# A change to a kernel

A Trainium2 kernel in Tile for eight cores. Each change is traced through the code before it is run; then its result is given, and at the end why.

## The inputs

From the reference program:

~~~python
kernel_name = 'mk_adj_ffn_d1_adj_r2_bdda69'
~~~

The reference program's inputs, by name, type and shape, before any split over the cores:

~~~text
x: bfloat16 [8192, 128]
adj: bfloat16 [8192, 8192]
L0_gnn_gcn_w: bfloat16 [128, 128]
L0_gnn_gcn_b: bfloat16 [128]
L0_gnn_ln_g: bfloat16 [128]
L0_gnn_ln_b: bfloat16 [128]
L0_gnn_w_in: bfloat16 [128, 512]
L0_gnn_conv_w: bfloat16 [256, 4]
L0_gnn_conv_b: bfloat16 [256]
L0_gnn_w_xp: bfloat16 [256, 40]
L0_gnn_w_dt: bfloat16 [8, 256]
L0_gnn_b_dt: bfloat16 [256]
L0_gnn_A_log: bfloat16 [256, 16]
L0_gnn_D_skip: bfloat16 [256]
L0_gnn_w_out: bfloat16 [256, 128]
L0_ffn_W_ih: bfloat16 [512, 128]
L0_ffn_W_hh: bfloat16 [512, 128]
L0_ffn_b_ih: bfloat16 [512]
L0_ffn_b_hh: bfloat16 [512]
L0_ffn_W_lin: bfloat16 [2, 128]
L0_ffn_b_lin: bfloat16 [2]
L0_ffn_fw_att: bfloat16 [1, 128]
L0_ffn_bw_att: bfloat16 [1, 128]
~~~

## The kernel

This version passes the check below. Lines that stand in the diff are not repeated here, as marked.

~~~python
import numpy as np
import concourse.bass as bass
from concourse import masks, mybir
A = mybir.ActivationFunctionType
O = mybir.AluOpType
BF = mybir.dt.bfloat16
F32 = mybir.dt.float32
G8 = [list(range(8))]
# ... lines 9 to 16 stand in the diff
    def __init__(self, tc, ins, outs):
        self.tc, self.nc, self.ins, self.out = tc, tc.nc, ins, outs[0]
    def load_x(self, wp):
        nc = self.nc
# ... lines 21 to 36 stand in the diff
        f = lambda k: ins["L0_ffn_" + k]
        def get(q, name, shape, src, dtype=BF):
            t = wp.tile(shape, dtype, name=name)
            q.dma_start(out=t[:] if len(src.shape) == len(shape) else t[:].rearrange("p a b -> p (a b)"), in_=src)
            return t
        sy, po = nc.sync, nc.gpsimd
# ... lines 43 to 50 stand in the diff
        sy.dma_start(out=R[2:4], in_=g("D_skip").rearrange("(m p) -> m p", p=P))
        sy.dma_start(out=R[4:5], in_=f("fw_att")[:, :])
        sy.dma_start(out=R[5:6], in_=f("bw_att")[:, :])
        sy.dma_start(out=R[6:8], in_=f("W_lin")[:, :])
        flat = g("A_log").rearrange("c n -> (c n)")
        for m in range(2):
            sy.dma_start(
                out=R[8 + 2 * m : 10 + 2 * m],
                in_=flat[bass.ds(self.pid * 256 + m * 2048, 256)].rearrange("(h l) -> h l", h=2),
            )
        self.w_in = get(sy, "w_in", [P, 512], g("w_in")[:, :])
        self.cw = get(
            sy, "cw", [P, 256, 4], g("conv_w")[:, :].rearrange("c k -> (c k)").unsqueeze(0).to_broadcast([P, 1024])
        )
        self.w_xp = get(po, "w_xp", [P, 2, 40], g("w_xp").rearrange("(m p) k -> p m k", p=P))
        self.w_dt = get(po, "w_dt", [8, 256], g("w_dt")[:, :])
        self.conv_row = get(po, "conv_row", [1, 256], row(g("conv_b")[:]))
        self.dt_row = get(po, "dt_row", [1, 256], row(g("b_dt")[:]))
        oh = np.zeros((32, 4, 8, 16), np.float32)
        for t in range(4):
            for c in range(8):
                oh[8 * t + c, t, c, :] = 1.0
        tab = nc.inline_tensor(oh.reshape(32, 512), name="oh_tab")
        self.oh = get(po, "oh", [32, 4, P], tab[:, :])
        tab = nc.inline_tensor(
            np.ascontiguousarray(oh.reshape(32, 4, 128).transpose(2, 1, 0)).reshape(128, 128), name="ohT_tab"
        )
        self.ohT = get(po, "ohT", [P, 4, 32], tab[:, :])
        self.w_out = get(po, "w_out", [P, 2, P], g("w_out").rearrange("(m p) d -> p m d", p=P))
        self.wih = get(po, "wih", [P, 4, P], f("W_ih").rearrange("(g p) d -> p g d", p=P))
        self.whh = get(po, "whh", [P, 4, P], f("W_hh").rearrange("(g p) d -> p g d", p=P))
        self.lb2 = wp.tile([2, 512], BF, name="lb2")
        po.dma_start(out=self.lb2[0:1], in_=row(f("b_ih")[:]))
        po.dma_start(out=self.lb2[1:2], in_=row(f("b_hh")[:]))
        self.blin = get(po, "blin", [P, 2], row(f("b_lin")[:]).to_broadcast([P, 2]))
        n = np.arange(32)
        before = (n[None, None, :] < (np.arange(4)[None, :] * 8 + np.arange(8)[:, None])[:, :, None]).astype(np.float32)
        tab = nc.inline_tensor(before.reshape(8, 128), name="before_tab")
        self.before = get(po, "before", [P, 4, 32], tab[bass.ds(self.pid, 1), :].to_broadcast([P, P]), F32)
    def prep_vectors(self, wp, pp):
        nc = self.nc
        ps = pp.tile([P, 8, P], BF, name="tp")
        nc.tensor.transpose(ps[:, 0, 0:16], self.rows_in[:], self.ident[0:16, 0:16])
        self.vec = wp.tile([P, 16], F32, name="vec")
        nc.scalar.activation(self.vec[:], ps[:, 0, 0:16], A.Copy)
        place = dict(ln_g=(0, 1), ln_b=(1, 1), D=(2, 2), fw=(4, 1), bw=(5, 1), W0=(6, 1), W1=(7, 1), alog=(8, 4))
        self.v = {k: self.vec[:, a : a + w] for k, (a, w) in place.items()}
    def prep_weights(self, wp, pp):
        nc = self.nc
        w_xp = self.w_xp
        self.wk = wp.tile([P, 4, 256], BF, name="wk")
        nc.vector.tensor_mul(
            self.wk[:],
            self.w_in[:, 0:256].unsqueeze(1).to_broadcast([P, 4, 256]),
            self.cw[:].rearrange("p c k -> p k c"),
        )
        ps = pp.tile([P, 8, P], BF, name="tp")
        for m in range(2):
            nc.tensor.transpose(ps[0:8, m], w_xp[:, m, 0:8], self.ident[:])
# ... lines 110 to 116 stand in the diff
        self.Aneg = wp.tile([P, 4], F32, name="Aneg")
        nc.scalar.activation(self.Aneg[:], self.v["alog"], A.Exp)
        nc.vector.tensor_scalar(self.Aneg[:], self.Aneg[:], -1.0, None, O.mult)
    def prep_lstm(self, wp, pp):
        nc = self.nc
        self.wihT = wp.tile([P, 4, P], BF, name="wihT")
        self.whhT = wp.tile([P, 4, P], BF, name="whhT")
        for src, dst in ((self.wih, self.wihT), (self.whh, self.whhT)):
            ps = pp.tile([P, 8, P], BF, name="tp")
            for k in range(4):
                nc.tensor.transpose(ps[:, k], src[:, GATES[k]], self.ident[:])
            nc.scalar.activation(dst[:], ps[:, 0:4], A.Copy)
        e = nc.gpsimd
        self.ones2 = wp.tile([2, 512], BF, name="ones2")
        e.memset(self.ones2[:], 1.0)
        self.thr = wp.tile([P, 1], F32, name="thr")
        e.tensor_sub(self.thr[:], self.blin[:, 0:1], self.blin[:, 1:2])
        self.fmb = wp.tile([P, 1], F32, name="fmb")
        e.tensor_sub(self.fmb[:], self.v["fw"], self.v["bw"])
        nfw = wp.tile([P, 1], F32, name="nfw")
        e.tensor_scalar(nfw[:], self.v["fw"], -1.0, None, O.mult)
        self.diag = {}
        for key, sc in (("2", 2.0), ("nfw", nfw[:]), ("fmb", self.fmb[:])):
            t = wp.tile([P, P], BF, name="diag" + key)
            e.tensor_scalar(t[:], self.ident[:], sc, None, O.mult)
            self.diag[key] = t
        self.W1c = wp.tile([P, P], BF, name="W1c")
        e.tensor_copy(self.W1c[:], self.v["W1"].to_broadcast([P, P]))
        self.W0c = wp.tile([P, P], BF, name="W0c")
        e.tensor_scalar(self.W0c[:], self.v["W0"].to_broadcast([P, P]), -1.0, None, O.mult)
    def rstd(self, out, var):
        nc = self.nc
        nc.scalar.activation(out, var, A.Ln, bias=self.eps[:])
        nc.scalar.activation(out, out, A.Exp, scale=-0.5)
    def norm_x(self, sp, dst):
        nc, tc = self.nc, self.tc
# ... lines 153 to 170 stand in the diff
            return
        s, j, hf = n // 8, n // 4 % 2, n % 4
        av = self.ins["adj"].rearrange("(s r j p) k -> s j r p k", s=NSEG, r=8, j=2)
        raw = self.pools["adj"].tile([P, 16, P], BF, name="raw")
        self.nc.sync.dma_start(
            out=raw[:].rearrange("p t k -> p (t k)"),
# ... lines 177 to 263 stand in the diff
        zp = pp.tile([P, 512], F32, name="fr")
        for m in range(2):
            nc.tensor.matmul(
                zp[:, m * 256 : m * 256 + 256],
                self.w_in[:, 256 + m * P : 256 + m * P + P],
                hT[:, 4:260],
                start=True,
                stop=True,
            )
        nc.gpsimd.tensor_copy(hT[:, 0:4], edge[:, bass.ds(self.gpid, 1)].rearrange("p o c -> p (o c)"))
        self.last_edge = edge
        yield
        xc = pp.tile([P, 512], F32, name="fr")
        for m in range(2):
            o = xc[:, m * 256 : m * 256 + 256]
# ... lines 279 to 286 stand in the diff
            for k in range(2):
                nc.tensor.matmul(o, self.wc[:, k, m * P : m * P + P], u[:, k], start=k == 0, stop=False)
            nc.tensor.matmul(o, self.dt_row[:, m * P : m * P + P], self.ones_row[:, 0:256], start=False, stop=True)
        bc = pp.tile([P, 512], F32, name="fr")
        for k in range(2):
# ... lines 292 to 301 stand in the diff
        nc.vector.tensor_tensor(dd[:, :, 0], half(sf), half(dp), O.max)
        nc.vector.tensor_mul(dd[:, :, 1], dd[:, :, 0], u[:])
# ... lines 304 to 311 stand in the diff
            for m in range(2):
                n += cc.remote_dma_broadcast_einops(
                    rx[m * 16 : m * 16 + 16], dd[:, m], remote_sem=sem, rearrange="R (S q) v t -> S q v R t"
                )
            n += cc.remote_dma_broadcast_einops(bca[:], bcs[:], remote_sem=sem, repeat="R p t -> S p R t")
            cc.wait_inc(sem, n, acquire=[rx[:], bca[:]])
        for m in range(2):
            nc.vector.scalar_tensor_tensor(
# ... lines 320 to 332 stand in the diff
            rep[key] = sp.tile([P, T], BF, name=key + "rep")
            nc.sync.dma_start(
                out=rep[key][:],
                in_=bca[lo : lo + 16].rearrange("n r t -> n (r t)").unsqueeze(0).to_broadcast([8, 16, T]),
            )
            if key == "B":
                self.load_dtu(s, 0)
        self.reps[s] = (dt, rep)
    def load_dtu(self, s, t):
        rx = self.ready[s][0]
        dtu = self.pools["scan"].tile([P, 2048], BF, name="dtu")
        self.nc.sync.dma_start(
            out=dtu[:],
# ... lines 346 to 394 stand in the diff
                    yp[:, b * 32 : b * 32 + 32], ch[t][:, b * P : b * P + P], self.ohT[:, t], start=t == 0, stop=t == 3
                )
            if b == 7:
# ... lines 398 to 406 stand in the diff
                yT[:].rearrange("p r j c -> p r (j c)"),
                ys[:].rearrange("p r j c -> p r (j c)"),
                remote_sem=sem,
                rearrange="R p S f -> S p R f",
# ... lines 411 to 423 stand in the diff
        y2 = sp.tile([P, 2, 256], BF, name="y2")
        yv = ps[:, 0:4].rearrange("p (m j) t -> p m (j t)", m=2)
        nc.vector.tensor_mul(y2[:], yv, sz[:])
# ... lines 427 to 433 stand in the diff
            xj = x2[:, j * P : j * P + P]
# ... lines 435 to 449 stand in the diff
            for v in range(2):
                nc.tensor.transpose(ps[:, v * 2 + j], both[:, v, j], self.ident[:])
# ... lines 452 to 459 stand in the diff
            cc.wait_inc(sem, n, acquire=[dst])
        yield
    def lstm(self, lp, pp):
        nc, tc = self.nc, self.tc
        G = pp.tile([P, 2, 4, 512], F32, name="G", bufs=1)
        hold = [None, None]
        delta = [None, None]
        bnd = [None, None]
        last_E = [None, None]
        for it in range(NITER):
            E = lp.tile([P, 40, 2], F32, name="E", bufs=2)
            nc.gpsimd.memset(E[:, 0:1], 0.0)
            for hf in range(2):
                two = lambda ap: ap.rearrange("p (s t) -> p s t", s=2)
                for g in range(4):
                    o = two(G[:, hf, g])
                    if it == 0:
                        nc.tensor.matmul(o, self.wihT[:, g], self.xT[:, 2 * hf : 2 * hf + 2, 1], start=True, stop=False)
                        nc.tensor.matmul(
                            G[:, hf, g], self.lb2[:, GATES[g] * P : GATES[g] * P + P], self.ones2[:], start=False, stop=True
                        )
                    else:
                        nc.tensor.matmul(
                            o, self.whhT[:, g], delta[hf][:, :, 0:256], start=False, stop=True, skip_group_check=True
                        )
                io = lp.tile([P, 2, 512], BF, name="io")
                sf = lp.tile([P, 512], F32, name="sf")
                tg = lp.tile([P, 512], BF, name="tg")
                nc.scalar.activation(tg[:], G[:, hf, 3], A.Tanh)
                nc.scalar.activation(io[:], G[:, hf, 0:2], A.Sigmoid)
                nc.scalar.activation(sf[:], G[:, hf, 2], A.Sigmoid)
                nc.vector.tensor_mul(tg[:], tg[:], io[:, 0])
                c = lp.tile([P, 2, 256], F32, name="c")
                for k in range(2):
                    sl = slice(k * 256, k * 256 + 256)
                    init = bnd[hf][:, k, 1:2] if it else 0.0
                    nc.vector.tensor_tensor_scan(c[:, k], sf[:, sl], tg[:, sl], init, O.mult, O.add)
                th = lp.tile([P, 2, 256], BF, name="th")
                nc.scalar.activation(th[:], c[:], A.Tanh)
                H = lp.tile([P, 2, 256], BF, name="H%d" % hf)
                nc.vector.tensor_mul(H[:], th[:], two(io[:, 1]))
                D = lp.tile([P, 2, 257], BF, name="D%d" % hf)
                if it:
                    nc.vector.tensor_sub(D[:, :, 1:257], H[:], hold[hf][:])
                else:
                    nc.vector.tensor_copy(D[:, :, 1:257], H[:])
                hold[hf] = H
                delta[hf] = D
                snd = lp.tile([P, 2, 2], F32, name="snd%d" % hf)
                nc.gpsimd.tensor_copy(snd[:, :, 0:1], H[:, :, 255:256])
                nc.gpsimd.tensor_copy(snd[:, :, 1:2], c[:, :, 255:256])
                dst = E[:, 1 + hf * 16 : 17 + hf * 16].rearrange("p (s r) v -> p s r v", s=2)
                with tc.collective(replica_groups=G8, shared_outs=[dst], sems=1) as cc:
                    (sem,) = cc.sems
                    n = cc.remote_dma_broadcast_einops(dst, snd[:], remote_sem=sem, repeat="R p s v -> S p s R v")
                    cc.wait_inc(sem, n, acquire=[dst])
                old = bnd[hf]
                bnd[hf] = lp.tile([P, 2, 2], F32, name="bnd%d" % hf)
                nc.vector.tensor_copy(
                    bnd[hf][:],
                    E[:, bass.ds(self.vpid + 16 * hf, 16)].rearrange("p (s r) v -> p s r v", s=2)[:, :, 0],
                )
                if it:
                    nc.vector.tensor_sub(D[:, :, 0:1], bnd[hf][:, :, 0:1], old[:, :, 0:1])
                else:
                    nc.vector.tensor_copy(D[:, :, 0:1], bnd[hf][:, :, 0:1])
        self.H = hold
        self.D = delta
    def attention(self, lp, pp):
        nc, tc = self.nc, self.tc
        w = lp.tile([P, 4, 256], BF, name="w", bufs=1)
        inc = lp.tile([P, 4, 256], BF, name="inc", bufs=1)
        tot = lp.tile([P, 4], F32, name="tot", bufs=1)
        one = lp.tile([P, 256], BF, name="one", bufs=1)
        nc.gpsimd.memset(one[:], 1.0)
        for hf in range(2):
            H = self.H[hf]
            ps = pp.tile([P, 2, 256], F32, name="lg", bufs=2)
            nc.tensor.matmul(ps[:], self.W1c[:], H[:], start=True, stop=False)
            nc.tensor.matmul(ps[:], self.W0c[:], H[:], start=False, stop=True)
            nc.vector.scalar_tensor_tensor(w[:, 2 * hf : 2 * hf + 2], ps[:], self.thr[:], H[:], O.is_gt, O.mult)
            for k in range(2):
                s = 2 * hf + k
                nc.vector.tensor_tensor_scan(inc[:, s], one[:], w[:, s], 0.0, O.mult, O.add)
        nc.vector.reduce_sum(tot[:], w[:], axis=mybir.AxisListType.X)
        tots = lp.tile([P, 4, 8], F32, name="tots", bufs=1)
        with tc.collective(replica_groups=G8, shared_outs=[tots[:]], sems=1) as cc:
            (sem,) = cc.sems
            n = cc.remote_dma_broadcast_einops(tots[:], tot[:], remote_sem=sem, repeat="R p s -> S p s R")
            cc.wait_inc(sem, n, acquire=[tots[:]])
        tv = tots[:].rearrange("p s r -> p (s r)")
        m8 = lp.tile([P, 4, 32], F32, name="m8", bufs=1)
        nc.vector.tensor_mul(m8[:], tv.unsqueeze(1).to_broadcast([P, 4, 32]), self.before[:])
        off = lp.tile([P, 4], F32, name="off", bufs=1)
        al = lp.tile([P, 1], F32, name="al", bufs=1)
        nc.vector.reduce_sum(off[:], m8[:], axis=mybir.AxisListType.X)
        nc.vector.reduce_sum(al[:], tv, axis=mybir.AxisListType.X)
        nc.vector.tensor_mul(al[:], al[:], self.v["bw"])
        nc.vector.tensor_scalar(off[:], off[:], self.fmb[:], al[:], O.mult, O.add)
        cb = lp.tile([P, 4, P], BF, name="cb", bufs=1)
        nc.vector.tensor_copy(cb[:], off[:].unsqueeze(2).to_broadcast([P, 4, P]))
        po = pp.tile([P, 4, 2, P], F32, name="po", bufs=1)
        res = lp.tile([P, 4, 2, P], BF, name="res", bufs=1)
        for s in range(4):
            H = self.H[s // 2][:, s % 2]
            for j in range(2):
                for i, (l, r) in enumerate(
                    (
                        (self.xT[:, s, 0], self.ident),
                        (H, self.diag["2"]),
                        (w[:, s], self.diag["nfw"]),
                        (inc[:, s], self.diag["fmb"]),
                    )
                ):
                    nc.tensor.matmul(po[:, s, j], l.rearrange("p (t j) -> p j t", j=2)[:, j], r[:], start=i == 0, stop=False)
                nc.tensor.matmul(po[:, s, j], cb[:, s], self.ident[:], start=False, stop=True)
        nc.vector.tensor_copy(res[:, 0:2], po[:, 0:2])
        nc.scalar.activation(res[:, 2:4], po[:, 2:4], A.Copy)
        fin = lp.tile([P, 4, 8, 2 * P], BF, name="fin", bufs=1)
        with tc.collective(replica_groups=G8, shared_outs=[fin[:]], sems=1) as cc:
            (sem,) = cc.sems
            n = cc.remote_dma_broadcast_einops(
                fin[:], res[:].rearrange("p s j d -> p s (j d)"), remote_sem=sem, repeat="R p s f -> S p s R f"
            )
            cc.wait_inc(sem, n, acquire=[fin[:]])
        nc.sync.dma_start(
# ... lines 586 to 613 stand in the diff
            self.xT = wp.tile([P, NSEG, 2, 256], BF, name="xT")
            self.state = wp.tile([P, 4], F32, name="state")
            with (
                tc.sbuf_pool(name="xn", bufs=1) as xp,
                tc.sbuf_pool(name="adj", bufs=ADJ_BUFS) as ap,
                tc.sbuf_pool(name="adjT", bufs=6) as atp,
                tc.sbuf_pool(name="work", bufs=2) as sp,
                tc.sbuf_pool(name="seg", bufs=3) as seg,
                tc.sbuf_pool(name="scan", bufs=2) as scp,
                tc.tile_pool(name="dram", bufs=2, space=bass.MemoryType.DRAM) as dp,
                tc.psum_pool(name="ps", bufs=2) as pp,
                tc.manual_schedule(),
            ):
                self.pools = dict(adj=ap, adjT=atp, work=sp, seg=seg, scan=scp, dram=dp, psum=pp)
                self.xn = xp.tile([P, 8, 8, P], BF, name="xn")
                self.load_x(wp)
# ... lines 630 to 654 stand in the diff
                with tc.psum_pool(name="ps3", bufs=1) as pp:
                    self.attention(lp, pp)
def kernel(tc, ins, outs):
    Kernel(tc, ins, outs).run()
~~~

## The check

Each version is built for the chip and then run in the instruction-level simulator with its race detector on. The run must end, and the outputs must be finite and agree with the reference within bounds. A version can fail by a data race, a semaphore race, a deadlock, NaN or inf, wrong values, a read of memory that it has not written, or a refusal by the build. The simulator fills memory that was never written with NaN and refuses most reads of bytes that still belong to an earlier tile. Tile gives a tile its slot at its first write; tiles of one tag take their slots in the order in which the code first writes them, while other ready work may be reordered; a deadlock over slots is found when the kernel is built. The race detector takes semaphore waits and drains, with what follows from them, as order. Queue order serves between TensorE's matmuls and transposes, except in the row-tile case below; on another engine it does not order a compute instruction's write after an earlier compute instruction's read, whatever the distance. It also counts as data races, when nothing orders them, two engines on one PSUM bank and 32-partition quadrant, reads included; two matmuls from different row tiles of one tiling mode into one bank and quadrant; and two Pool instructions in which different Q7 cores both read or both write the same 16 partitions, the cores being counted from each operand's start partition. A wait on an engine's compute instruction covers its earlier compute instructions. Most reads of SBUF or PSUM bytes last written under another tensor's name are refused, padding included.

## Change 1, to the kernel above

~~~diff
--- before.py
+++ after.py
@@ -9,8 +9,12 @@
 P = 128
 NSEG = 4
 NITER = 6
+LAG = 4
+RATE = 2.25
+LOAD_HOPS = 5
 ADJ_BUFS = 5
 GATES = (0, 3, 1, 2)
+EXP_LN = "natural_log_exp_and_others"
 def input_shard_spec():
     return {}
 class Kernel:
@@ -21,16 +25,18 @@
         self.xo = wp.tile([P, NSEG, 2, P], BF, name="xo")
         xv = self.ins["x"].rearrange("(s r j p) d -> s p r j d", s=NSEG, r=8, j=2)
         for s in range(NSEG):
-            nc.sync.dma_start(
+            (nc.sync, nc.scalar)[s % 2].dma_start(
                 out=self.xo[:, s],
                 in_=xv[s][:, bass.ds(self.pid, 1)].rearrange("p r j d -> p (r j) d"),
             )
         self.ident = wp.tile([P, P], BF, name="ident")
         masks.make_identity(nc, self.ident[:])
-        self.ones_row = wp.tile([1, 512], BF, name="ones_row")
-        nc.gpsimd.memset(self.ones_row[:], 1.0)
         self.eps = wp.tile([P, 1], F32, name="eps")
         nc.gpsimd.memset(self.eps[:], 1e-5)
+        nc.scalar.preload_act_table_set(EXP_LN)
+        self.rows_in = wp.tile([16, P], BF, name="rows_in")
+        nc.gpsimd.memset(self.rows_in[:], 0.0)
+        self.ones_row = wp.tile([1, 512], BF, name="ones_row")
     def load_consts(self, wp):
         nc, ins = self.nc, self.ins
         g = lambda k: ins["L0_gnn_" + k]
@@ -43,8 +49,7 @@
         row = lambda ap: ap.unsqueeze(0)
         self.gcn_w = get(sy, "gcn_w", [P, P], g("gcn_w")[:, :])
         self.gcn_b = get(sy, "gcn_b", [1, P], row(g("gcn_b")[:]))
-        self.rows_in = wp.tile([16, P], BF, name="rows_in")
-        nc.vector.memset(self.rows_in[:], 0.0)
+        po.memset(self.ones_row[:], 1.0)
         R = self.rows_in
         sy.dma_start(out=R[0:1], in_=row(g("ln_g")[:]))
         sy.dma_start(out=R[1:2], in_=row(g("ln_b")[:]))
@@ -110,7 +115,7 @@
         xpT = wp.tile([8, 2, P], BF, name="xpT")
         nc.vector.tensor_copy(xpT[:], ps[0:8, 0:2])
         self.wc = wp.tile([P, 2, 256], BF, name="wc")
-        pw = pp.tile([P, 512], F32, name="fr")
+        pw = pp.tile([P, 512], F32, name="misc", bufs=1)
         for m in range(2):
             nc.tensor.matmul(pw[:, m * 256 : m * 256 + 256], xpT[:, m], self.w_dt[:], start=True, stop=True)
         nc.vector.tensor_copy(self.wc[:].rearrange("p m c -> p (m c)"), pw[:])
@@ -153,18 +158,25 @@
         mine = sp.tile([P, 8, P], BF, name="xn_mine", bufs=1)
         mv = sp.tile([P, 8, 2], F32, name="mv", bufs=1)
         rs = sp.tile([P, 8], F32, name="rs8", bufs=1)
-        for i in range(8):
-            st = sp.tile([P, 6], F32, name="st")
-            nc.vector.bn_stats(st[:], self.xo[:, i // 2, i % 2])
-            nc.vector.bn_aggr(mv[:, i], st[:])
-        self.rstd(rs[:], mv[:, :, 1])
-        for i in range(8):
-            nc.vector.tensor_scalar(
-                mine[:, i], self.xo[:, i // 2, i % 2], mv[:, i, 0:1], rs[:, i : i + 1], O.subtract, O.mult
-            )
         with tc.collective(replica_groups=G8, shared_outs=[dst[:]], sems=1) as cc:
             (r,) = cc.sems
-            n = cc.remote_dma_broadcast_einops(dst[:], mine[:], remote_sem=r, repeat="R p i d -> S p R i d")
+            n = 0
+            for h in range(2):
+                sl = slice(4 * h, 4 * h + 4)
+                for i in range(4 * h, 4 * h + 4):
+                    st = sp.tile([P, 6], F32, name="st", bufs=4)
+                    nc.vector.bn_stats(st[:], self.xo[:, i // 2, i % 2])
+                    nc.vector.bn_aggr(mv[:, i], st[:])
+                self.rstd(rs[:, sl], mv[:, sl, 1])
+            for h in range(2):
+                sl = slice(4 * h, 4 * h + 4)
+                for i in range(4 * h, 4 * h + 4):
+                    (nc.gpsimd if i % 4 == 3 else nc.vector).tensor_scalar(
+                        mine[:, i], self.xo[:, i // 2, i % 2], mv[:, i, 0:1], rs[:, i : i + 1], O.subtract, O.mult
+                    )
+                n += cc.remote_dma_broadcast_einops(
+                    dst[:, :, sl], mine[:, sl], remote_sem=r, repeat="R p i d -> S p R i d"
+                )
             cc.wait_inc(r, n, acquire=[dst[:]])
     def load_adj(self, n):
         if n >= 32:
@@ -177,87 +189,101 @@
             in_=av[s][j][bass.ds(self.pid, 1), :, hf * 2048 : hf * 2048 + 2048].rearrange("r p k -> (r p) k"),
         )
         self.raws[n] = raw
-    def gcn(self, s, lag, split):
-        nc = self.nc
-        sp, pp = self.pools["work"], self.pools["psum"]
-        hT = self.pools["seg"].tile([P, 4 + 256], BF, name="hT")
-        self.hT[s] = hT
+    def adj_stream(self):
+        nc = self.nc
+        pp = self.pools["psum"]
         aT = {}
-        agg = {}
+        todo = []
         def mm(q):
-            j, hf = q // 4, q % 4
+            b, hf = q // 4, q % 4
             if hf == 0:
-                agg[j] = pp.tile([P, P], F32, name="agg", bufs=1)
+                self.agg[b] = pp.tile([P, P], F32, name="agg", bufs=1)
             for k in range(16):
                 nc.tensor.matmul(
-                    agg[j][:], self.xn[:, k // 2, hf * 2 + k % 2], aT[q][:, k],
+                    self.agg[b][:], self.xn[:, k // 2, hf * 2 + k % 2], aT[q][:, k],
                     start=hf + k == 0, stop=hf == 3 and k == 15,
                 )
             del aT[q]
-        def rows(j):
-            aggT = sp.tile([P, P], BF, name="aggT")
-            nc.scalar.activation(aggT[:], agg[j][:], A.Copy)
-            hp = pp.tile([P, 512], F32, name="fr")
-            nc.tensor.matmul(hp[:, 0:P], aggT[:], self.gcn_w[:], start=True, stop=False)
-            nc.tensor.matmul(hp[:, 0:P], self.ones_row[:, 0:P], self.gcn_b[:], start=False, stop=True)
-            hr = sp.tile([P, P], F32, name="hr")
-            nc.scalar.activation(hr[:], hp[:, 0:P], A.Relu)
-            st = sp.tile([P, 6], F32, name="st")
-            mv = sp.tile([P, 2], F32, name="mv1")
-            nc.vector.bn_stats(st[:], hr[:])
-            nc.vector.bn_aggr(mv[:], st[:])
-            rs = sp.tile([P, 1], F32, name="rs1")
-            self.rstd(rs[:], mv[:, 1:2])
-            hn = sp.tile([P, P], BF, name="hn")
-            nc.vector.tensor_scalar(hn[:], hr[:], mv[:, 0:1], rs[:], O.subtract, O.mult)
-            ps = pp.tile([P, 8, P], BF, name="tp")
-            nc.tensor.transpose(ps[:, 0], hn[:], self.ident[:])
-            nc.scalar.activation(
-                hT[:, 4 + j * P : 4 + j * P + P], ps[:, 0], A.Identity, bias=self.v["ln_b"], scale=self.v["ln_g"]
-            )
-        for q in range(8 + lag):
-            if q < 8:
-                n = s * 8 + q
-                raw = self.raws.pop(n)
-                aT[q] = self.pools["adjT"].tile([P, 16, P], BF, name="aT")
-                for i in range(2):
-                    ps = pp.tile([P, 8, P], BF, name="tp")
-                    for k in range(8):
-                        nc.tensor.transpose(ps[:, k], raw[:, i * 8 + k], self.ident[:])
-                    if (q * 2 + i) % split == split - 1:
-                        nc.vector.tensor_copy(aT[q][:, i * 8 : i * 8 + 8], ps[:])
-                    else:
-                        nc.scalar.activation(aT[q][:, i * 8 : i * 8 + 8], ps[:], A.Copy)
-                    if i == 1:
-                        self.load_adj(n + ADJ_BUFS)
-                        if q >= lag:
-                            mm(q - lag)
-                    yield
-            else:
-                mm(q - lag)
+            if hf == 3:
+                aggT = self.pools["work"].tile([P, P], BF, name="aggT")
+                nc.scalar.activation(aggT[:], self.agg.pop(b)[:], A.Copy)
+                self.chains.append(self.rows(b, aggT))
+        for q in range(32):
+            raw = self.raws.pop(q)
+            aT[q] = self.pools["adjT"].tile([P, 16, P], BF, name="aT")
+            for i in range(2):
+                ps = pp.tile([P, 8, P], BF, name="tp")
+                for k in range(8):
+                    nc.tensor.transpose(ps[:, k], raw[:, i * 8 + k], self.ident[:])
+                if (q * 2 + i) % self.split == self.split - 1:
+                    nc.vector.tensor_copy(aT[q][:, i * 8 : i * 8 + 8], ps[:])
+                else:
+                    nc.scalar.activation(aT[q][:, i * 8 : i * 8 + 8], ps[:], A.Copy)
+                if i == 1:
+                    self.load_adj(q + ADJ_BUFS)
+                    todo.append(q)
+                if len(todo) > LAG:
+                    mm(todo.pop(0))
+                if todo and q >= 2 * LAG and len(todo) > 1:
+                    mm(todo.pop(0))
                 yield
-            if q - lag == 3:
-                rows(0)
-        rows(1)
-        yield
+        while todo:
+            mm(todo.pop(0))
+            yield
+    def rows(self, b, aggT):
+        nc = self.nc
+        sp, pp = self.pools["work"], self.pools["psum"]
+        s, j = b // 2, b % 2
+        if j == 0:
+            self.hT[s] = self.pools["seg"].tile([P, 4 + 256], BF, name="hT")
+        hT = self.hT[s]
+        yield
+        yield from self.take("misc")
+        hp = pp.tile([P, 512], F32, name="misc", bufs=1)
+        nc.tensor.matmul(hp[:, 0:P], aggT[:], self.gcn_w[:], start=True, stop=False)
+        nc.tensor.matmul(hp[:, 0:P], self.ones_row[:, 0:P], self.gcn_b[:], start=False, stop=True)
+        hr = sp.tile([P, P], F32, name="hr")
+        nc.scalar.activation(hr[:], hp[:, 0:P], A.Relu)
+        self.locks.discard("misc")
+        yield
+        st = sp.tile([P, 6], F32, name="st", bufs=4)
+        mv = sp.tile([P, 2], F32, name="mv1")
+        nc.vector.bn_stats(st[:], hr[:])
+        nc.vector.bn_aggr(mv[:], st[:])
+        rs = sp.tile([P, 1], F32, name="rs1")
+        self.rstd(rs[:], mv[:, 1:2])
+        yield
+        hn = sp.tile([P, P], BF, name="hn")
+        nc.vector.tensor_scalar(hn[:], hr[:], mv[:, 0:1], rs[:], O.subtract, O.mult)
+        yield
+        ps = pp.tile([P, 8, P], BF, name="tp")
+        nc.tensor.transpose(ps[:, 0], hn[:], self.ident[:])
+        nc.vector.tensor_scalar(
+            hT[:, 4 + j * P : 4 + j * P + P], ps[:, 0], self.v["ln_g"], self.v["ln_b"], O.mult, O.add
+        )
+        if j == 1:
+            self.chains.append(self.front(s))
+        yield
+    def take(self, key):
+        while key in self.locks:
+            yield
+        self.locks.add(key)
     def front(self, s):
         nc, tc = self.nc, self.tc
         sp, pp, seg = self.pools["work"], self.pools["psum"], self.pools["seg"]
+        yield from self.take("front")
         hT = self.hT.pop(s)
         edge = seg.tile([P, 9, 4], BF, name="edge")
         if s == 0:
             nc.vector.memset(edge[:, 0], 0.0)
         else:
             nc.gpsimd.tensor_copy(edge[:, 0], self.last_edge[:, 8])
-        while self.cc_busy:
-            yield
         with tc.collective(replica_groups=G8, shared_outs=[edge[:, 1:9]], sems=1) as cc:
             (r,) = cc.sems
             n = cc.remote_dma_broadcast_einops(
                 edge[:, 1:9], hT[:, 256:260], remote_sem=r, repeat="R p c -> S p R c"
             )
             cc.wait_inc(r, n, acquire=[edge[:, 1:9]])
-        yield
         sz = seg.tile([P, 2, 256], BF, name="sz")
         u = sp.tile([P, 2, 256], BF, name="u")
         flat = lambda t: t[:].rearrange("p m t -> p (m t)")
@@ -279,8 +305,11 @@
             for k in range(4):
                 nc.tensor.matmul(o, self.wk[:, k, m * P : m * P + P], hT[:, 1 + k : 257 + k], start=k == 0, stop=False)
             nc.tensor.matmul(o, self.conv_row[:, m * P : m * P + P], self.ones_row[:, 0:256], start=False, stop=True)
+        yield
         nc.scalar.activation(flat(sz), zp[:], A.Silu)
         nc.scalar.activation(flat(u), xc[:], A.Silu)
+        nc.scalar.preload_act_table_set(EXP_LN)
+        yield
         dp = pp.tile([P, 512], F32, name="fr")
         for m in range(2):
             o = dp[:, m * 256 : m * 256 + 256]
@@ -292,10 +321,11 @@
             nc.tensor.matmul(bc[0:32, 0:256], self.w_xp[:, k, 8:40], u[:, k], start=k == 0, stop=k == 1)
         sf = sp.tile([P, 512], F32, name="sf", bufs=1)
         nc.vector.tensor_scalar(sf[:], dp[:], 30.0, None, O.min)
+        bcs = sp.tile([32, 256], BF, name="bcs")
+        nc.vector.tensor_copy(bcs[:], bc[0:32, 0:256])
+        yield
         nc.scalar.activation(sf[:], sf[:], A.Exp)
         nc.scalar.activation(sf[:], sf[:], A.Ln, bias=1.0)
-        bcs = sp.tile([32, 256], BF, name="bcs")
-        nc.scalar.activation(bcs[:], bc[0:32, 0:256], A.Copy)
         yield
         dd = sp.tile([P, 2, 2, 256], BF, name="dd")
         half = lambda t: t[:].rearrange("p (m t) -> p m t", m=2)
@@ -304,8 +334,6 @@
         uds = seg.tile([P, 2, 256], BF, name="uds")
         rx = self.pools["dram"].tile([32, 2, 8, 256], BF, name="rx")
         bca = self.pools["dram"].tile([32, 8, 256], BF, name="bca")
-        while self.cc_busy:
-            yield
         with tc.collective(replica_groups=G8, shared_outs=[rx[:], bca[:]], sems=1) as cc:
             (sem,) = cc.sems
             n = 0
@@ -320,13 +348,18 @@
                 uds[:, m], u[:, m], self.v["D"][:, m : m + 1], sz[:, m], O.mult, O.mult
             )
         self.ready[s] = (rx, bca, sz, uds)
-        yield
+        self.locks.discard("front")
+        yield
+        self.load_scan(s)
+        for _ in range(LOAD_HOPS):
+            yield
+        self.loaded.add(s)
     def load_scan(self, s):
         nc = self.nc
         rx, bca, _, _ = self.ready[s]
         sp = self.pools["scan"]
         T = 2048
-        dt = sp.tile([32, T], BF, name="dt", bufs=1)
+        dt = sp.tile([32, T], BF, name="dt")
         nc.sync.dma_start(out=dt[:], in_=rx[:, 0].rearrange("c r t -> c (r t)"))
         rep = {}
         for key, lo in (("B", 0), ("C", 16)):
@@ -346,49 +379,45 @@
             in_=rx[8 * t : 8 * t + 8, 1].rearrange("c r t -> c (r t)").unsqueeze(1).to_broadcast([8, 16, 2048]),
         )
         self.dtus[s, t] = dtu
-    def decays(self, s, t):
+    def decays(self, s, t, half):
         nc = self.nc
         dt = self.reps[s][0]
-        dA = self.pools["scan"].tile([P, 2048], F32, name="dA")
-        for c in range(4):
-            ps = self.pools["psum"].tile([P, 512], F32, name="rep", bufs=3)
+        if half == 0:
+            self.dAs[s, t] = self.pools["scan"].tile([P, 2048], F32, name="dA")
+        dA = self.dAs[s, t]
+        for c in range(2 * half, 2 * half + 2):
+            ps = self.pools["psum"].tile([P, 512], F32, name="rep")
             nc.tensor.matmul(ps[:], self.oh[:, t], dt[:, c * 512 : c * 512 + 512], start=True, stop=True)
             nc.scalar.activation(dA[:, c * 512 : c * 512 + 512], ps[:], A.Exp, scale=self.Aneg[:, t : t + 1])
-        self.dAs[s, t] = dA
-    def scan(self, s):
-        nc = self.nc
-        sp, pp = self.pools["scan"], self.pools["psum"]
-        T = 2048
-        ch = []
-        self.load_scan(s)
-        self.decays(s, 0)
-        for t in range(4):
-            dA, dtu, rep = self.dAs.pop((s, t)), self.dtus.pop((s, t)), self.reps[s][1]
-            if t < 3:
-                self.load_dtu(s, t + 1)
-            nc.vector.tensor_mul(dtu[:], dtu[:], rep["B"][:])
-            h = sp.tile([P, T], BF, name="h")
-            hc = sp.tile([P, T], BF, name="hc%d" % t, bufs=1)
-            for c in range(2):
-                sl = slice(c * 1024, c * 1024 + 1024)
-                init = h[:, 1023:1024] if c else (0.0 if s == 0 else self.state[:, t : t + 1])
-                nc.vector.tensor_tensor_scan(h[:, sl], dA[:, sl], dtu[:, sl], init, O.mult, O.add)
-                if c == 1 and s < NSEG - 1:
-                    nc.gpsimd.tensor_copy(self.state[:, t : t + 1], h[:, T - 1 : T])
-                nc.gpsimd.tensor_mul(hc[:, sl], h[:, sl], rep["C"][:, sl])
-                if c == 0:
-                    yield
-            if t < 3:
-                self.decays(s, t + 1)
-            ch.append(hc)
-            yield
-        self.chs[s] = ch
+    def scan_step(self, s, t, c):
+        nc = self.nc
+        sp = self.pools["scan"]
+        dA, dtu, rep = self.dAs[s, t], self.dtus[s, t], self.reps[s][1]
+        if c == 0:
+            self.h = sp.tile([P, 2048], BF, name="h")
+            self.chs.setdefault(s, []).append(sp.tile([P, 2048], BF, name="hc%d" % t, bufs=1))
+        h, hc = self.h, self.chs[s][t]
+        sl = slice(c * 1024, c * 1024 + 1024)
+        nc.vector.tensor_mul(dtu[:, sl], dtu[:, sl], rep["B"][:, sl])
+        init = h[:, 1023:1024] if c else (0.0 if s == 0 else self.state[:, t : t + 1])
+        nc.vector.tensor_tensor_scan(h[:, sl], dA[:, sl], dtu[:, sl], init, O.mult, O.add)
+        if c == 1 and s < NSEG - 1:
+            nc.gpsimd.tensor_copy(self.state[:, t : t + 1], h[:, 2047:2048])
+        nc.gpsimd.tensor_mul(hc[:, sl], h[:, sl], rep["C"][:, sl])
+        ns, nt = (s, t + 1) if t < 3 else (s + 1, 0)
+        if c == 0 and t < 3:
+            self.load_dtu(s, t + 1)
+        if ns in self.loaded and ((ns, nt) not in self.dAs or c == 1):
+            for half in (range(2) if c == 1 and (ns, nt) not in self.dAs else (c,)):
+                self.decays(ns, nt, half)
     def back(self, s):
         nc, tc = self.nc, self.tc
         sp, pp, seg = self.pools["work"], self.pools["psum"], self.pools["seg"]
         _, _, sz, uds = self.ready.pop(s)
         ch = self.chs.pop(s)
-        yp = pp.tile([P, 512], F32, name="fr")
+        yield
+        yield from self.take("misc")
+        yp = pp.tile([P, 512], F32, name="misc", bufs=1)
         for b in range(16):
             for t in range(4):
                 nc.tensor.matmul(
@@ -398,9 +427,8 @@
                 yield
         ys = sp.tile([P, 8, 2, 32], BF, name="ys")
         nc.scalar.activation(ys[:].rearrange("p r j c -> p (r j c)"), yp[:], A.Copy)
+        self.locks.discard("misc")
         yT = sp.tile([P, 8, 2, 32], BF, name="yT")
-        while self.cc_busy:
-            yield
         with tc.collective(replica_groups=G8, shared_outs=[yT[:]], sems=1) as cc:
             (sem,) = cc.sems
             n = cc.remote_dma_broadcast_einops(
@@ -411,13 +439,15 @@
             )
             cc.wait_inc(sem, n, acquire=[yT[:]])
         yield
-        ps = pp.tile([P, 8, P], BF, name="tp")
         tmp = sp.tile([P, 2, 2, P], BF, name="tmp", bufs=1)
         for m in range(2):
             for j in range(2):
                 nc.gpsimd.tensor_copy(
                     tmp[:, m, j].rearrange("p (r q) -> p r q", r=8), yT[:, :, j, m * 16 : m * 16 + 16]
                 )
+        yield
+        yield
+        ps = pp.tile([P, 8, P], BF, name="tp")
         for m in range(2):
             for j in range(2):
                 nc.tensor.transpose(ps[:, m * 2 + j], tmp[:, m, j], self.ident[:])
@@ -427,7 +457,8 @@
         nc.vector.tensor_add(y2[:], y2[:], uds[:])
         yield
         both = sp.tile([P, 2, 2, P], BF, name="both")
-        x2 = pp.tile([P, 512], F32, name="fr")
+        yield from self.take("misc")
+        x2 = pp.tile([P, 512], F32, name="misc", bufs=1)
         mv = sp.tile([P, 2, 2], F32, name="mv2")
         rs = sp.tile([P, 2], F32, name="rs2")
         for j in range(2):
@@ -435,15 +466,17 @@
             for m in range(2):
                 nc.tensor.matmul(xj, y2[:, m, j * P : j * P + P], self.w_out[:, m], start=m == 0, stop=False)
             nc.tensor.matmul(xj, self.ident[:], self.xo[:, s, j], start=False, stop=True)
-            st = sp.tile([P, 6], F32, name="st")
+            st = sp.tile([P, 6], F32, name="st", bufs=4)
             nc.vector.bn_stats(st[:], xj)
             nc.vector.bn_aggr(mv[:, j], st[:])
         self.rstd(rs[:], mv[:, :, 1])
+        yield
         nc.scalar.activation(both[:, 0], x2[:, 0:256].rearrange("p (j d) -> p j d", j=2), A.Copy)
         for j in range(2):
             nc.vector.tensor_scalar(
                 both[:, 1, j], x2[:, j * P : j * P + P], mv[:, j, 0:1], rs[:, j : j + 1], O.subtract, O.mult
             )
+        self.locks.discard("misc")
         yield
         ps = pp.tile([P, 8, P], BF, name="tp")
         for j in range(2):
@@ -452,8 +485,6 @@
         snd = self.xT[:, s]
         nc.vector.tensor_copy(snd.rearrange("p v t -> p (v t)"), ps[:, 0:4].rearrange("p a t -> p (a t)"))
         dst = self.x2all[:, :, s * 2048 : s * 2048 + 2048].rearrange("p v (r t) -> p v r t", r=8)
-        while self.cc_busy:
-            yield
         with tc.collective(replica_groups=G8, shared_outs=[dst], sems=1) as cc:
             (sem,) = cc.sems
             n = cc.remote_dma_broadcast_einops(dst, snd, remote_sem=sem, repeat="R p v t -> S p v R t")
@@ -586,28 +617,52 @@
             out=self.out.rearrange("(s r p j) d -> p (s r) (j d)", s=4, r=8, j=2),
             in_=fin[:].rearrange("p s r f -> p (s r) f"),
         )
-    def weave(self, main, aux):
-        live = [[g, a, n, 0.0] for g, a, n in aux]
-        k = 0
-        done = False
-        while not done or live:
-            for e in list(live):
-                if k < e[1]:
-                    continue
-                e[3] += e[2]
-                while e[3] >= 1.0:
-                    e[3] -= 1.0
-                    if next(e[0], "end") == "end":
-                        live.remove(e)
-                        break
-            if not done and next(main, "end") == "end":
-                done = True
-            k += 1
+    def hop(self):
+        for g in list(self.chains):
+            if next(g, "end") == "end":
+                self.chains.remove(g)
+    def pipeline(self, wp, pp):
+        adj = self.adj_stream()
+        self.split = 2
+        n = 0
+        while 0 not in self.loaded:
+            next(adj, None)
+            if n == 5:
+                self.prep_vectors(wp, pp)
+            if n == 8:
+                self.prep_weights(wp, pp)
+            self.hop()
+            n += 1
+        self.split = 4
+        self.decays(0, 0, 0)
+        self.decays(0, 0, 1)
+        credit = 0.0
+        for s in range(NSEG):
+            while s not in self.loaded:
+                next(adj, None)
+                self.hop()
+            if (s, 0) not in self.dAs:
+                self.decays(s, 0, 0)
+                self.decays(s, 0, 1)
+            for t in range(4):
+                for c in range(2):
+                    self.scan_step(s, t, c)
+                    for _ in range(3):
+                        self.hop()
+                        credit += RATE / 3
+                        if credit >= 1.0:
+                            credit -= 1.0
+                            next(adj, None)
+            if s == 0:
+                self.prep_lstm(wp, pp)
+            self.chains.append(self.back(s))
+        while self.chains:
+            self.hop()
     def run(self):
         nc, tc = self.nc, self.tc
         self.pid = nc.partition_id()
         self.vpid = self.gpid = self.pid
-        self.cc_busy = False
+        self.chains, self.locks, self.loaded, self.agg = [], set(), set(), {}
         self.raws, self.hT, self.ready, self.reps, self.dtus, self.dAs, self.chs = {}, {}, {}, {}, {}, {}, {}
         with tc.sbuf_pool(name="w", bufs=1) as wp, tc.tile_pool(name="keep", bufs=1, space=bass.MemoryType.DRAM) as kp:
             self.x2all = kp.tile([P, 2, 8192], BF, name="x2all")
@@ -630,25 +685,8 @@
                 for n in range(ADJ_BUFS):
                     self.load_adj(n)
                 self.norm_x(sp, self.xn)
-                g0 = self.gcn(0, 4, 2)
                 self.load_consts(wp)
-                for i, _ in enumerate(g0):
-                    if i == 12:
-                        self.prep_vectors(wp, pp)
-                self.prep_weights(wp, pp)
-                self.weave(self.gcn(1, 1, 2), [(self.front(0), 0, 0.5)])
-                self.prep_lstm(wp, pp)
-                for s in range(NSEG):
-                    aux = []
-                    if s + 1 < NSEG:
-                        aux.append((self.front(s + 1), 1, 1.0))
-                    if s > 0:
-                        aux.append((self.back(s - 1), 1, 1.0))
-                    if s + 2 < NSEG:
-                        aux.append((self.gcn(s + 2, 1, 4), 0, 2.25))
-                    self.weave(self.scan(s), aux)
-                for _ in self.back(NSEG - 1):
-                    pass
+                self.pipeline(wp, pp)
             with tc.sbuf_pool(name="lstm", bufs=2) as lp:
                 with tc.psum_pool(name="ps2", bufs=1) as pp, tc.manual_schedule():
                     self.lstm(lp, pp)
~~~

### Trace

**Step 1. Hunks in order.**
- Constants LAG, RATE and LOAD_HOPS, and a table-set name.
- `load_x`: alternate DMA queues. The `rows_in` memset moves to Pool, and `ones_row` is allocated here but filled in `load_consts`.
- `prep_weights`: `pw` moves from tag `fr` to tag `misc` (1 buf).
- `norm_x`: two halves, two broadcasts, one semaphore; some `mine` rows on Pool.
- `gcn` becomes `adj_stream` plus `rows`; tags `aT` (6), `agg` (1), `misc` (1), `st` (4).
- `front`: string locks, one early yield removed, others added; it calls `load_scan` itself.
- `load_scan`: `dt` gets 2 bufs.
- `decays` by halves, `rep` 2 bufs; `scan` becomes `scan_step`.
- `back`: a leading yield, and `misc` under the lock.
- `weave` becomes `hop` and `pipeline`.

**Step 2. PSUM.** `tp` 2, `fr` 2, `misc` 1, `agg` 1 and `rep` 2 make 8 banks of 2 KiB, the whole of PSUM. Before, it was 2+2+1+3 = 8. The count fits.

**Step 3. Moved first writes.** `po.memset(self.ones_row[:], 1.0)` is in `load_consts`, which runs before `pipeline`; the first reader is `rows`. `rows_in` is zeroed on all 16 rows before the row DMAs. Every byte has a writer under its own name.

**Step 4. `norm_x`.** Half h covers `dst[:, :, 4h:4h+4]`, shape [128,8,4,128], from `mine[:, sl]`. The two broadcasts add to `n`, and the only wait is for the total, so no partial count is trusted. Pool's `tensor_scalar` has SBUF operands only, which suits an engine that cannot reach PSUM. Closed by `cc.wait_inc(r, n, ...)`.

**Step 5. `adj_stream`.** Calls are numbered from 0, two per q. At q=4, i=1, `todo` has 5 entries and mm(0) runs; at q=7 (call 15) mm(3) ends b=0. From q=8 both halves drain: mm(4) at call 16, up to mm(7) at call 19, which ends b=1. After that mm(q-1) runs at i=1 of q, so b=2 ends at call 25, b=3 at 33, b=4 at 41, b=5 at 49, b=6 at 57 and b=7 at 64. At most five `aT` are live against six slots. `agg` is read by the `aggT` copy before the next b. No fault.

**Step 6. Warm-up hops.** `rows` appends `front` at its fifth hop: `rows(1)` runs at hops 19 to 23, and `front(0)` starts at 24. `front` takes: f1 edge and zp, f2 xc, f3 Silu, f4 dp/bc, f5 Exp/Ln, f6 dd and broadcast, f7 `load_scan`, f12 loaded. So segment 0 is loaded at n=35, after calls 0 to 35. `prep_weights` at n=8 uses `misc` while no chain holds it.

**Step 7. Scan of segment 0.** It has 8 steps of 3 hops, H1 to H24. Credit 0.75 per hop gives calls 36, 37, 38 at H2, H3, H4, then three in every four hops. `rows(3)` appends `front(1)` at H2, so f1 is H3, `load_scan(1)` is H9 and loaded is H14. Call 49 falls at H19; `rows(5)` runs H20 to H24 and appends `front(2)` at H24.

**Step 8. `dtu`, 2 slots.** At H9 (after step t=1, c=0) the live tiles are (0,1) and (0,2); (1,0) waits for (0,1), freed at the next step on VectorE. (0,3) then takes (0,2)'s slot. Could the blocked sync queue starve the scan? The raws needed soon were queued five q earlier, so no cycle forms. `load_scan(2)` falls at H31 and `load_scan(3)` at H51, each during the preceding segment's scan; two segments are never prefetched at once.

**Step 9. `hc`, 1 slot per t.** After H24, `self.chains.append(self.back(s))` gives chains = [rows(5), front(2), back(0)], with only its end left in rows(5). Step (1,0,0) then emits `nc.gpsimd.tensor_mul(hc[:, sl], ...)`, the first write of hc0 for segment 1. The slot still belongs to hc0 of segment 0, whose readers are the yp matmuls of `back(0)`, not yet emitted. Waiting on a reader emitted later is not fatal by itself: the old `weave` started `back` at k=1, after the first `hc` write too.

**Step 10. What is issued before yp?** At H25 `front(2)` f1 emits on Pool `tensor_copy(edge[:, 0], ...)` and `tensor_copy(hT[:, 0:4], ...)`, both after the hc multiply. `back(0)` only reaches its new leading `yield`. At H26 the list order runs `front(2)` first: the xc matmuls read `hT[:, 1 + k : 257 + k]`, so taps 0 to 2 need columns 1 to 3 from the Pool copy. Only then does `back(0)` take `misc` and emit yp.

The wait circle in issue order is:
- PE: xc waits for Pool's copy into `hT[:, 0:4]`.
- Pool: that copy stands behind the hc0(1) multiply; the Trainium skill's PSUM page gives the GpSimd queue as strict FIFO.
- The multiply waits for hc0(0) to be released by yp.
- PE: yp stands behind xc; the TensorE page has matmuls start and complete in program order.

**Step 11. Did the old order have it?** In the old weave, `front` yielded after its edge collective (k=1), emitted zp at k=2 and xc at k=3, while `back` emitted yp in halves at k=1 and k=2. There xc followed all of yp, so the circle was open. The removed yield in `front` and the added one in `back` close it.

**Step 12. Can reordering break it?** Other ready Pool work could be moved ahead of the slot-starved multiply, which would open the circle. The block runs under `tc.manual_schedule()`, whose name suggests that emitted order is kept; its code is not printed. This is the main uncertainty.

**Step 13. Other segments.** `front(3)` f1 is H45 and f4 is H48, before `back(1)` emits yp at H50; f6 at H50 has no PE work. Segments 2 and 3 are clear. `misc` held by `back` at H31 is freed at H32 before `rows(6)` asks. `dt` grows by 4 KiB a partition; the total is not formed here.

**Step 14. Weighing.** One fault stands: the hc0 / hT / xc / yp circle at the start of segment 1's scan, with fixed trip counts, so it would occur on every run if emitted order holds. The forecast is a deadlock, likely found when slots are assigned at build; a pass remains possible if Pool work is reordered around the blocked multiply.

Verdict before the run: it deadlocks (chance of passing: 36 in 100).

### Result

The version deadlocked.

~~~text
concourse.bass_interp.DeadlockException: Deadlock detected!
Tile hc0_1696 (needed by I-1699, InstTensorTensor from kernel.py::406) is waiting for a slot of tag 'hc0' (without tag= or offset=, a tile's tag is its name) of pool 'scan' (bufs=1); all of that tag's slots are held by hc0_1109.
Tile dtu_1941 (needed by I-1942, InstDMACopy from kernel.py::377) is waiting for a slot of tag 'dtu' (without tag= or offset=, a tile's tag is its name) of pool 'scan' (bufs=2); all of that tag's slots are held by dtu_1330, dtu_1700.
If the tiles on a line above must be live at the same time, raise bufs= for their tag or give some of them another tag.
Core 0, ins I-1710, InstTensorCopy from kernel.py::280 deadlocked waiting for instruction I-1699, InstTensorTensor from kernel.py::406 to start in instruction I-1710
Core 0, ins I-1711, InstRemoteDMABroadcastHostgenTriggerAnt from kernel.py::281 deadlocked waiting for instruction I-1710, InstTensorCopy from kernel.py::280 to start in instruction I-1711
Core 0, ins I-1712, InstRegisterAlu from kernel.py::281 deadlocked waiting for instruction I-1711, InstRemoteDMABroadcastHostgenTriggerAnt from kernel.py::281 to start in instruction I-1712
Core 0, ins I-1713, InstRemoteDMABroadcastHostgenTriggerAnt from kernel.py::283 deadlocked waiting for instruction I-1711, InstRemoteDMABroadcastHostgenTriggerAnt from kernel.py::281 to complete in instruction I-1713
Core 0, ins I-1713, InstRemoteDMABroadcastHostgenTriggerAnt from kernel.py::283 deadlocked waiting for instruction I-1712, InstRegisterAlu from kernel.py::281 to start in instruction I-1713
Core 0, ins I-1714, InstRemoteWaitInc from kernel.py::286 deadlocked waiting for instruction I-1713, InstRemoteDMABroadcastHostgenTriggerAnt from kernel.py::283 to complete in instruction I-1714
Core 0, ins I-1714, InstRemoteWaitInc from kernel.py::286 deadlocked waiting for instruction I-1711, InstRemoteDMABroadcastHostgenTriggerAnt from kernel.py::281 to start in instruction I-1714
[cut]
~~~

## Trying a fix

Step 10 found this fault. I-1699 is segment 1's first hc0 multiply, writing `hc0_1696`; `hc0_1109` is segment 0's tile; I-1710 is `front(2)`'s edge copy, stuck behind it on Pool. The stalled `dtu_1941` follows. All of yp must be emitted ahead of xc.

~~~diff
--- before.py
+++ after.py
@@ -416,5 +416,4 @@
         _, _, sz, uds = self.ready.pop(s)
         ch = self.chs.pop(s)
-        yield
         yield from self.take("misc")
         yp = pp.tile([P, 512], F32, name="misc", bufs=1)
@@ -656,5 +655,5 @@
             if s == 0:
                 self.prep_lstm(wp, pp)
-            self.chains.append(self.back(s))
+            self.chains.insert(0, self.back(s))
         while self.chains:
             self.hop()
~~~

`back(0)` now emits yp at H25 and H26, each time ahead of `front(2)`, so xc follows all of yp. Only zp and adjacency matmuls fall between, and none needs a later Pool result. `misc` is free at H25, and `back(1)` gets the same order. No memory is added. The risk is a second fault in the later segments or the final phases, which the run never reached; a pass is likelier. Chance of passing: 80 in 100.

The patched version passed the check.

The run confirms that the patched order passes; it was not run on a chip. The patch cures the fault, giving up the leading `yield`. "must be emitted ahead of xc" is too strong: a second `hc0` slot would also open the circle, if space allows. "Only zp and adjacency matmuls fall between" is false: `decays` rep matmuls also lie between the multiply and yp, and only zp lies between the yp halves.

## Why change 1 failed

In this block, under `tc.manual_schedule()`, a first write that waits for its slot held what stood behind it on its engine, so the old tile's last reader must not stand behind work that needs one of those held instructions. On TensorE, yp likewise stood behind xc in the order in which this block emits them, under the same `tc.manual_schedule()`. Before the change, the `yield` after the edge collective put xc at k=3, behind both halves of yp. The printed messages show the slot and Pool's side of the circle. The TensorE side is read from the code, and the patch, which changes only when the work of `back` is emitted, bears it out.

On a chip. The build stops while the instructions are being ordered, so no program exists and nothing reaches a chip.

The trace in hindsight. The forecast was right. Step 10 decided it and holds; step 11 names the two yields that matter. Removing the leading `yield` alone would still have left the second half of yp behind xc at H26, so this repair changed the place in the chain list as well.

Step 12's doubt, whether ready Pool work could be moved ahead of the blocked multiply, is settled by "waiting for instruction I-1699" under I-1710: it was not. Step 12 did rest on unprinted code and said so. The space total in step 13 is settled by the passing run: the patched version has the tiles and `bufs` of change 1, so they fit. Step 5 leaves out mm(8), which runs at call 20; none of its later calls changes by it. Step 8 leaves the `dtu` tag without a cycle of its own, which agrees with a repair that does not touch it.

To carry over. When a change moves yields or the turn order of interleaved generators, list for each tag whose slots are reused the last reader of the old tile and the first writer of the new one. Then check that nothing queued ahead of that reader waits, directly or through other engines, for that writer or for work queued behind it.
